# A change to a kernel

A Trainium2 kernel in raw Bass for eight cores. Each change is traced through the code before it is run; then its result is given, and at the end why.

## The inputs

The reference program's inputs, by name, type and shape, before any split over the cores:

~~~text
L0_attn_x: float32 [8, 512, 128]
L0_attn_w_q: float32 [128, 64]
L0_attn_w_k: float32 [128, 64]
L0_attn_w_v1: float32 [128, 64]
L0_attn_w_v2: float32 [64, 128]
L0_ffn_w_gate: int32 [384, 128]
L0_ffn_w_up: int32 [384, 128]
L0_ffn_w_down: int32 [128, 384]
L1_attn_gamma: float32 [128]
L1_attn_beta: float32 [128]
L1_attn_Wq: float32 [128, 1024]
L1_attn_Wv: float32 [128, 1024]
L1_attn_Wr: float32 [128, 1024]
L1_attn_u_bias: float32 [8, 128]
L1_attn_v_bias: float32 [8, 128]
L1_attn_Wout: float32 [1024, 128]
L1_attn_bout: float32 [128]
L1_ffn_w_gate: float32 [352, 128]
L1_ffn_w_up: float32 [352, 128]
L1_ffn_w_down: float32 [128, 352]
L2_attn_w_attn: float32 [128, 384]
L2_attn_w_proj: float32 [128, 128]
L2_attn_embk: float32 [128, 8]
L2_attn_embv: float32 [128, 8]
L2_ffn_w_gate: float32 [352, 128]
L2_ffn_w_up: float32 [352, 128]
L2_ffn_w_down: float32 [128, 352]
L3_attn_Wq_down: float32 [128, 1024]
L3_attn_Wk_down: float32 [128, 1024]
L3_attn_Wv_down: float32 [128, 1024]
L3_attn_Wq_up_c: float32 [64, 4]
L3_attn_Wq_up_e: float32 [64, 4]
L3_attn_Wk_up_c: float32 [64, 4]
L3_attn_Wk_up_e: float32 [64, 4]
L3_attn_Wv_up: float32 [64, 8]
L3_attn_Wc: float32 [128, 128]
L3_ffn_router_w: float32 [128, 8]
L3_ffn_router_b: float32 [8]
L3_ffn_expert_up: float32 [8, 512, 128]
L3_ffn_expert_down: float32 [8, 128, 512]
~~~

## The kernel

This version passes the check below. Parts that the changes do not touch are left out, as marked.

~~~python
from contextlib import ExitStack
import numpy as np
import concourse.bass as bass
from concourse import mybir
F32 = mybir.dt.float32
BF16 = mybir.dt.bfloat16
I32 = mybir.dt.int32
ALU = mybir.AluOpType
ACT = mybir.ActivationFunctionType
AX = mybir.AxisListType
P = 128
D = 128
B, S = 8, 512
NT = S // P
# ... lines 15 to 19 left out
E, FF = 8, 512
FC = FF // P
class Event:
    def __init__(self, scope, name, step=1):
        self.sem, self.step = scope.sem(name), step
    def at(self, n):
        return self.sem, n * self.step
class Slots:
    def __init__(self, scope, name, per):
        self.sem, self.per = scope.sem(name), per
    def at(self, i, n):
        return self.sem, i * self.per + n
# ... lines 32 to 38 left out
class Scope:
    def __init__(self, nc, stack, prefix):
        self.nc, self.stack, self.prefix = nc, stack, prefix
# ... lines 42 to 46 left out
    def sb(self, name, shape, dt=F32):
        return self.stack.enter_context(self.nc.sbuf_tensor(self.prefix + name, shape, dt))
    def ps(self, name, shape, dt=F32):
        return self.stack.enter_context(self.nc.psum_tensor(self.prefix + name, shape, dt))
# ... lines 51 to 53 left out
    def ev(self, name):
        return Event(self, name)
# ... lines 56 to 93 left out
        self.peak, self.scale, self.rscale = [m.sb("q_" + s, [P, n // 16]) for s in ("peak", "scale", "rscale")]
WARMING = 4
HN, HD = 16, 8
ITEMS = HN * NT
# ... lines 98 to 113 left out
def send_terms(eng, dram, parts, made, side, sem):
    whole = dram[:, :]
# ... lines 116 to 127 left out
def layers_0_and_1(nc, w, x_in, kept, x_out):
    H, F = 8, 128
# ... lines 130 to 140 left out
    with ExitStack() as stack:
# ... lines 142 to 158 left out
        low, total, inv = m.sb("low", [P, 2, NT]), m.sb("total", [P, 2, NT]), m.sb("inv", [P, NT])
        prob, probT = m.sb("prob", [P, 3, S]), m.sb("probT", [P, 2, S])
        g_th, g = m.sb("g_th", [P, S]), m.sb("g", [P, 2, S])
# ... lines 162 to 175 left out
        zeros = m.sb("zeros", [P, kept.W])
# ... lines 177 to 187 left out
        pY, pF, pG, pU = [m.ps(n, [P, S]) for n in ("pY", "pF", "pG", "pU")]
        pS, pP = m.ps("pS", [P, 2, S]), m.ps("pP", [P, 2, S])
        x_read = [m.sem(f"x_read{s}") for s in range(B)]
        first_loaded, loaded, pool_set = [m.sem(n) for n in ("first_loaded", "loaded", "pool_set")]
# ... lines 192 to 198 left out
        scored, low_made, exp_made = per("scored", NT), per("low_made", NT), per("exp_made", NT)
        probT_ready, probT_kept, attended = per("probT_ready", NT), per("probT_kept", NT), per("attended", NT)
# ... lines 201 to 255 left out
        with nc.Block() as block:
# ... lines 257 to 351 left out
            def _(dve):
# ... lines 353 to 393 left out
                def attention_out(i):
                    dve.wait_ge(*exp_made.at(i, NT))
                    if i:
                        dve.wait_ge(*s_made.at(i - 1, 1))
                    dve.reciprocal(inv[:, :], total[:, i % 2, :]).then_inc(inv_made.sem, 1)
                    dve.wait_ge(*inv_made.at(i, 1))
                    dve.wait_ge(*attended.at(i, NT))
                    if i:
                        dve.wait_ge(*gated.at(i - 1, 1))
                    dve.tensor_tensor(tokens(s_out[:, :]), tokens(pY[:, :]), inv[:, :].unsqueeze(2).to_broadcast([P, NT, D]), ALU.mult).then_inc(s_made.sem, 1)
# ... lines 404 to 410 left out
                def gate_out(i):
                    dve.wait_ge(*ffn_tanh.at(i, 1))
                    if i >= 2:
                        dve.wait_ge(*gated.at(i - 2, 1))
                    dve.scalar_tensor_tensor(g[:, i % 2, :], g_th[:, :], 1.0, pF[:, :], ALU.add, ALU.mult).then_inc(g_made.sem, 1)
# ... lines 416 to 571 left out
                def inverse(k):
                    dve.wait_ge(*exp1_made.at(k + 1))
                    if k >= 2:
                        dve.wait_ge(*normed.at(k - 1))
                    dve.reciprocal(inv1[:, k % 2, :], total1[:, k % 2, :]).then_inc(inv1_made.sem, 1)
# ... lines 577 to 603 left out
            def _(act):
# ... lines 605 to 620 left out
                def gate(i, c):
                    act.wait_ge(*gate_ready.at(i, c + 1))
                    act.activation(th[:, c % 2, :], pG[:, :], ACT.Tanh).then_inc(gate_tanh.sem, 1)
# ... lines 624 to 730 left out
                def exps1(k):
# ... lines 732 to 736 left out
                    for b in range(GROUP):
                        cut = slice(b * P, (b + 1) * P)
# ... lines 739 to 765 left out
                def keep_mix(k):
                    act.wait_ge(*mixed.at(k + 1))
                    act.activation(mixT[:, :, k * GT:(k + 1) * GT].rearrange("p h t -> p t h"), mix_bank(k).rearrange("p (t h) -> p t h", h=H),
                                   ACT.Identity, bias=betaT[:, :], scale=gammaT[:, :]).then_inc(mix_kept.sem, 1)
# ... lines 770 to 786 left out
                for c in range(HC4):
                    act.wait_ge(*hid1T_ready.at(c + 1))
                    rows_of = min(P, HID4 - c * P)
                    act.copy(hid1T[0:rows_of, c, :], (pG[:, :], pU[:, :], pT)[c][0:rows_of, :]).then_inc(hid1T_kept.sem, 1)
                act.wait_ge(*ffn1_ready.at(1))
                act.activation(g_th[:, :], pF[:, :], ACT.Tanh).then_inc(ffn1_tanh.sem, 1)
            @block.tensor
            def _(pe):
                def scores(i, t):
                    if t >= 2:
                        pe.wait_ge(*exp_made.at(i, t - 1))
                    elif i:
                        pe.wait_ge(*exp_made.at(i - 1, t + 3))
                    n = (t + 1) * P
                    pe.matmul(pS[:, t % 2, 0:n], qT[:, i % 2, t * P:n], xnT[:, i % 2, 0:n], start=True, stop=True)
                    pe.matmul(pS[:, t % 2, t * P:n], identb[:, :], maskb[:, :], start=False, stop=True,
                              skip_group_check=True).then_inc(scored.sem, 1)
                def turn(i, t):
                    pe.wait_ge(*exp_made.at(i, t + 1))
# ... lines 806 to 834 left out
                def attend(i, t):
                    pe.wait_ge(*probT_kept.at(i, t + 1))
                    if t == 0 and i:
                        pe.wait_ge(*s_made.at(i - 1, 1))
                    for u in range(t + 1):
                        last = pe.matmul(pY[:, t * P:(t + 1) * P], probT[:, t % 2, u * P:(u + 1) * P], v[:, i % 2, u, :],
                                         start=(u == 0), stop=(u == t))
                    last.then_inc(attended.sem, 1)
                def gate(i, c):
                    if i == 0 and c == 0:
                        pe.wait_ge(*ffn_made.at(1))
                    if c:
                        pe.wait_ge(*gate_made.at(i, c))
                    else:
                        pe.wait_ge(*q_kept.at(i, 1))
                    pe.matmul(pG[:, :], wg[:, c * P:(c + 1) * P], xnT[:, i % 2, :], start=True, stop=True).then_inc(gate_ready.sem, 1)
# ... lines 851 to 856 left out
                def down(i, t):
                    pe.wait_ge(*h_made.at(i, HC))
                    if t == 0 and i:
                        pe.wait_ge(*g_made.at(i - 1, 1))
                    for c in range(HC):
                        last = pe.matmul(pF[:, t * P:(t + 1) * P], hT[i % 2][:, c, t * P:(t + 1) * P], wd[:, c * D:(c + 1) * D],
                                         start=(c == 0), stop=(c == HC - 1))
                    if t == NT - 1:
                        last.then_inc(ffn_ready.sem, 1)
# ... lines 866 to 912 left out
                def turn_own():
                    pe.wait_ge(*xq_made.at(1))
                    pe.wait_ge(*exp_made.at(B - 1, NT))
# ... lines 916 to 931 left out
                pe.matmul(pY[:, D:2 * D], wqT[:, :], wkT[:, :], start=True, stop=True).then_inc(products_ready.sem, 1)
# ... lines 933 to 1013 left out
                pe.wait_ge(*exp_made.at(B - 1, NT))
# ... lines 1015 to 1124 left out
def layer2(nc, w, kept, x_in, x_out):
    SB, TB = 3, 3
# ... lines 1127 to 1129 left out
    W = kept.W
    straight = kept.straight
    SLOTS = kept.SLOTS
    STEP = S + P
    with ExitStack() as stack:
# ... lines 1135 to 1142 left out
        vz = m.sb("vz", [P, NT, HN, P // 2])
# ... lines 1144 to 1149 left out
        wc = m.sb("wc", [P, D])
# ... lines 1151 to 1157 left out
        nothing = m.sb("nothing", [P, 1])
        low, total, inv, invT = m.sb("low", [P, ITEMS]), m.sb("total", [P, P]), m.sb("inv", [P, P]), m.sb("invT", [P, P])
        prob, probT = m.sb("prob", [P, 3, (NT - 1) * STEP + W]), m.sb("probT", [P, 3, S])
# ... lines 1161 to 1163 left out
        inv_rows, yT = qf, kf
# ... lines 1165 to 1167 left out
        g_th, g_a = [z[:, :].rearrange("p (t d) -> p t d", t=NT) for z in (rest_q, rest_k)]
        pS, pT = m.ps("pS", [P, SB, S]), m.ps("pT", [P, TB, S])
        pY, pA = m.ps("pY", [P, S]), m.ps("pA", [P, S])
        gate_bank = lambda t: (pS[:, 0, :], pS[:, 1, :], pS[:, 2, :], pA[:, :])[t]
        up_bank = lambda t: (pT[:, 1, :], pY[:, :], pT[:, 0, :], pT[:, 2, :])[t]
        out_bank = lambda n: pS[:, (2, 0)[n], :]
# ... lines 1174 to 1176 left out
        def skewed(dram, h):
            whole = straight(dram, h)
            return bass.AP(whole.tensor, whole.offset + 1, [[W + 1, P], [P * W, NT], [1, R]])
        loaded, first_loaded, pool_set, dve_set = [m.sem(n) for n in ("loaded", "first_loaded", "pool_set", "dve_set")]
# ... lines 1181 to 1197 left out
        vz_cleared, v_kept = m.ev("vz_cleared"), m.ev("v_kept")
# ... lines 1199 to 1201 left out
        ffn_ready, g_tanh = m.ev("ffn_ready"), m.ev("g_tanh")
        places_ready, places_kept = m.ev("places_ready"), m.ev("places_kept")
        scored, low_made, exp_made = m.ev("scored"), m.ev("low_made"), m.ev("exp_made")
        far_made = m.ev("far_made")
        probT_ready, attended = m.ev("probT_ready"), m.ev("attended")
# ... lines 1207 to 1209 left out
        inv_spread, yT_made, s_ready = m.ev("inv_spread"), m.ev("yT_made"), m.ev("s_ready")
        chain = m.ev("chain")
        HH = HN // 2
# ... lines 1213 to 1231 left out
        bank_of = {one: r % TB for r, one in enumerate(turns)}
# ... lines 1233 to 1241 left out
        weights = [(last_k[:, :], w["L2_last_k"]), (place_k[:, :], w["L2_place_k"]), (place_last[:, :], w["L2_place_last"]),
                   (place_v[:, :], w["L2_place_v"]), (every_last_v[:, :], w["L2_last_v"][0, 0:HD].partition_broadcast(R)),
# ... lines 1244 to 1250 stand in the diff
                for dst, src in first_weights:
                    sp.dma_start(dst, src).then_inc(first_loaded, 16)
                for dst, src in weights:
                    sp.dma_start(dst, src).then_inc(loaded, 16)
                for side in (qs, ks):
                    sp.dma_start(side[KR6:, :, :].rearrange("p h t -> p (h t)"), w["no_terms"][0, :].partition_broadcast(P - KR6)).then_inc(rows_cleared.sem, 16)
# ... lines 1257 to 1266 left out
                def send_band(k):
                    if k >= SLOTS:
                        sp.wait_ge(*of_head(band_read, k - SLOTS))
                    sp.wait_ge(*exp_made.at(NT * (k + 1)))
                    whole = prob[:, k % 3, :]
# ... lines 1272 to 1305 left out
            def _(pool):
                pool.memset(half[:, :], -0.5).then_inc(pool_set, 1)
                pool.memset(eps[:, :], EPS).then_inc(pool_set, 1)
                pool.memset(q4.half_step[:, :], 0x1FFFFF).then_inc(pool_set, 1)
                pool.memset(place_wide[:, :, :], 0.0).then_inc(pool_set, 1)
                pool.memset(no_b[:, :], 0.0).then_inc(pool_set, 1)
                pool.memset(total[:, :], 1.0).then_inc(pool_set, 1)
                pool.memset(nothing[:, :], 0.0).then_inc(pool_set, 1)
                pool.memset(places[:, :], 0.0).then_inc(pool_set, 1)
                pool.memset(place_vz[:, :, :], 0.0).then_inc(pool_set, 1)
                pool.memset(prob[:, :, 0:P], 0.0).then_inc(pool_set, 1)
# ... lines 1317 to 1326 left out
                for n, (_, j) in enumerate(TERMS):
                    pool.dma_start(places[n * HD:(n + 1) * HD, :], place_p[j][:, :]).then_inc(spread, 16)
                pool.wait_ge(pool_set, 10)
            @block.vector
            def _(dve):
                dve.wait_ge(pool_set, 3)
# ... lines 1333 to 1355 left out
                dve.wait_ge(pool_set, 10)
# ... lines 1357 to 1370 left out
                def lowest(n):
# ... lines 1372 to 1375 left out
                    if t >= 2:
                        start = far[:, t % 2:t % 2 + 1]
                        dve.tensor_reduce(start, pS[:, n % SB, 0:near], AX.X, ALU.min).then_inc(far_made.sem, 1)
# ... lines 1379 to 1384 left out
                def keep(n):
                    dve.wait_ge(*probT_ready.at(n + 1))
                    if n >= 3:
                        dve.wait_ge(*attended.at(n - 2))
                    dve.tensor_copy(probT[:, n % 3, 0:k_of(n)], pT[:, bank_of["item", n], 0:k_of(n)]).then_inc(probT_kept_dve.sem, 1)
# ... lines 1390 to 1402 left out
                dve.wait_ge(*exp_made.at(ITEMS))
                dve.reciprocal(inv[:, :], total[:, :]).then_inc(inv_made.sem, 1)
# ... lines 1405 to 1408 left out
                dve.wait_ge(*g_tanh.at(1))
                out_of = lambda z: z.rearrange("p (t d) -> p t d", t=NT)
                link.then(dve.scalar_tensor_tensor(g_a[:, :, :], g_th[:, :, :], 1.0, out_of(pA[:, :]), ALU.add, ALU.mult))
                dve.wait_ge(*band_attended.at(HN))
                for n in range(2):
                    dve.tensor_tensor(yT[:, n * S // 2:(n + 1) * S // 2], pY[:, n * S // 2:(n + 1) * S // 2], inv_rows[:, n * S // 2:(n + 1) * S // 2], ALU.mult).then_inc(yT_made.sem, 1)
                for n in range(2):
                    mine = slice(n * NT // 2, (n + 1) * NT // 2)
                    dve.wait_ge(*s_ready.at(n + 1))
# ... lines 1418 to 1420 left out
            def _(act):
                act.wait_ge(pool_set, 7)
                act.copy(vz[:, :, :, :], nothing[:, :].to_broadcast([P, NT * HN * P // 2])).then_inc(vz_cleared.sem, 1)
                act.wait_ge(*xT_ready.at(1))
                act.copy(xnT[:, :], pS[:, 0, :]).then_inc(xT_kept.sem, 1)
                act.wait_ge(pool_set, 6)
                act.wait_ge(*made_places.at(2))
                for h in range(LEAD):
                    act.dma_start(place_wide[h * HD:(h + 1) * HD, h, :], place_k[:, :]).then_inc(wide_spread, 16)
                act.wait_ge(*proj_ready.at(1))
                act.copy(qf[:, :], pA[:, :]).then_inc(q_kept.sem, 1)
                act.wait_ge(*q_kept.at(1))
                act.copy(qp[:, 0, :], qf[:, :]).then_inc(q_first.sem, 1)
                act.wait_ge(*proj_ready.at(2))
                act.activation(kf[:, :], pS[:, 2, :], ACT.Identity, bias=minus_last[:, :], scale=-float(np.float32(HD ** -0.5))).then_inc(k_kept.sem, 1)
                act.wait_ge(*k_kept.at(1))
                act.copy(kp[:, 0, :], kf[:, :]).then_inc(k_first.sem, 1)
                def keep_places(h):
# ... lines 1439 to 1441 left out
                    act.copy(by_place[:, h % 2, :, :], pA[:, :].rearrange("p (t r) -> p t r", t=NT)).then_inc(places_kept.sem, 1)
                act.wait_ge(*xqT_ready.at(1))
                act.copy(xqT[:, :], pT[:, 2, :]).then_inc(xqT_kept.sem, 1)
                act.wait_ge(*proj_ready.at(3))
                act.wait_ge(*vz_cleared.at(1))
# ... lines 1447 to 1449 left out
                for t in range(NT):
# ... lines 1451 to 1455 left out
                    act.activation(th[:, t % 2, :], gate_bank(t)[:, 0:HID4], ACT.Tanh, scale=0.5).then_inc(gate_tanh.sem, 1)
                def exps(n):
                    h = n // NT
                    act.wait_ge(*low_made.at(n + 1))
                    if n == 0:
                        act.wait_ge(pool_set, 10)
# ... lines 1462 to 1464 left out
                    act.activation(prob[:, h % 3, at_prob(n):at_prob(n) + k_of(n)], pS[:, n % SB, 0:k_of(n)], ACT.Exp, bias=low[:, n:n + 1], scale=-1.0,
                                   accum_out=total[:, total_at(n):total_at(n) + 1]).then_inc(exp_made.sem, 1)
                def keep(n):
                    act.wait_ge(*probT_ready.at(n + 1))
                    if n >= 3:
                        act.wait_ge(*attended.at(n - 2))
                    act.copy(probT[:, n % 3, 0:k_of(n)], pT[:, bank_of["item", n], 0:k_of(n)]).then_inc(probT_kept_act.sem, 1)
                def keep_band(h):
# ... lines 1473 to 1475 left out
                    act.copy(bandT[:, h % 2, :], pT[:, bank_of["band", h], :]).then_inc(bandT_kept.sem, 1)
                def keep_hidden():
                    for c in range(HC4):
                        act.wait_ge(*hidT_ready.at(c + 1))
                        rows_of = min(P, HID4 - c * P)
                        act.copy(hidT[0:rows_of, c, :], pS[0:rows_of, c, :]).then_inc(hidT_kept.sem, 1)
                def gate():
                    act.wait_ge(*ffn_ready.at(1))
                    act.activation(g_th[:, :, :], pA[:, :].rearrange("p (t d) -> p t d", t=NT), ACT.Tanh, scale=0.5).then_inc(g_tanh.sem, 1)
# ... lines 1485 to 1498 left out
            def _(pe):
# ... lines 1500 to 1514 left out
                def by_places(h):
# ... lines 1516 to 1521 left out
                    for t in range(NT):
                        cut = slice(t * P, (t + 1) * P)
# ... lines 1524 to 1534 left out
                pe.wait_ge(pool_set, 6)
# ... lines 1536 to 1551 left out
                def scores(n):
                    h, t, k = n // NT, n % NT, k_of(n)
                    if n >= SB:
                        pe.wait_ge(*exp_made.at(n - SB + 1))
                    pe.matmul(pS[:, n % SB, 0:k], qs[:, h, t * P:k], ks[:, h, 0:k], start=True, stop=True)
                    pe.matmul(pS[:, n % SB, t * P:k], identb[:, :], maskb[:, :], start=False, stop=True,
                              skip_group_check=True).then_inc(scored.sem, 1)
                def turn(n):
                    pe.wait_ge(*exp_made.at(n + 1))
# ... lines 1561 to 1565 left out
                def attend(n):
                    h, t = n // NT, n % NT
                    kept_wait(pe, n)
                    for u in range(t + 1):
                        last = pe.matmul(pY[half_rows(h), t * P:(t + 1) * P], vz[:, u, h, :], probT[:, n % 3, u * P:(u + 1) * P],
                                         start=False, stop=True, skip_group_check=True)
                    last.then_inc(attended.sem, 1)
# ... lines 1573 to 1578 left out
                def attend_band(h):
# ... lines 1580 to 1582 left out
                    pe.matmul(pY[half_rows(h), :], place_vz[:, h, :], bandT[:, h % 2, :], start=False, stop=True,
                              skip_group_check=True).then_inc(band_attended.sem, 1)
                def turn_hidden():
                    pe.wait_ge(*exp_made.at(ITEMS))
# ... lines 1587 to 1593 left out
                def down():
                    pe.wait_ge(*hidT_kept.at(HC4))
                    for t in range(NT):
                        for c in range(HC4):
                            rows_of = min(P, HID4 - c * P)
                            last = pe.matmul(pA[:, t * D:(t + 1) * D], hidT[0:rows_of, c, t * P:(t + 1) * P], wd[0:rows_of, c, :],
                                             start=(c == 0), stop=(c == HC4 - 1))
                    last.then_inc(ffn_ready.sem, 1)
                def turn_inverse():
                    pe.wait_ge(*inv_made.at(1))
                    pe.transpose(pS[:, 0, 0:P], inv[:, :], ident[:, :]).then_inc(invT_ready.sem, 1)
# ... lines 1605 to 1611 left out
                for n in range(ITEMS + NT * LAG + 3):
# ... lines 1613 to 1627 left out
                    if 0 <= n - 5 < ITEMS:
                        attend(n - 5)
                    if (n - 3) % NT == 3 and 0 <= (n - 3) // NT - LAG < HN:
                        attend_band((n - 3) // NT - LAG)
                for n in range(2):
                    pe.wait_ge(*yT_made.at(n + 1))
                    for t in range(n * NT // 2, (n + 1) * NT // 2):
                        last = pe.matmul(out_bank(n)[:, t * P:(t + 1) * P], yT[:, t * P:(t + 1) * P], wc[:, :], start=True, stop=True)
                    last.then_inc(s_ready.sem, 1)
def layer3(nc, w, kept, x_in, x_out, result, result_sent):
    PIECES = 3
# ... lines 1639 to 1648 stand in the diff
        half, eps, table_out = m.sb("half", [P, NT]), m.sb("eps", [P, NT]), m.sb("table_out", [P, 1])
        stat, mv, rstd = m.sb("stat", [P, NT, 6]), m.sb("mv", [P, NT, 2]), m.sb("rstd", [P, NT])
        xn, xnT = m.sb("xn", [P, NT, D]), m.sb("xnT", [P, S])
# ... lines 1652 to 1662 stand in the diff
        hid = m.sb("hid", [P, 2, FC, S])
        acc, g_th, g_a = m.sb("acc", [P, NT, D]), m.sb("g_th", [P, NT, D]), m.sb("g_a", [P, NT, D])
# ... lines 1665 to 1674 stand in the diff
        terms_read = [m.sem(f"terms_read{c}") for c in range(CHUNKS)]
        stats_made = m.ev("stats_made")
        centred, rstd_made, xn_made = m.ev("centred"), m.ev("rstd_made"), m.ev("xn_made")
# ... lines 1678 to 1680 left out
        q_full, k_full, q_first, k_first, q_split, k_split = [m.ev(n) for n in ("q_full", "k_full", "q_first", "k_first", "q_split", "k_split")]
        vz_cleared, v_kept = m.ev("vz_cleared"), m.ev("v_kept")
        scored, low_made = m.ev("scored"), m.ev("low_made")
# ... lines 1684 to 1700 stand in the diff
            moe += [("up", e, c) for c in range(FC)] + [("down", e - 1, t) for t in range(NT)]
        first, last_of = 4 * FC, len(moe) - 2 * FC - 1
        plan = [("route", 0, 0)] + moe[:first]
# ... lines 1704 to 1710 left out
        with nc.Block() as block:
            @block.sync
            def _(sp):
# ... lines 1714 to 1727 left out
                for n in range(2):
                    mine = slice(n * NT // 2, (n + 1) * NT // 2)
                    sp.wait_ge(*x_made.at(n + 1))
                    sp.dma_start(result.rearrange("(t p) d -> p t d", p=P)[:, mine, :], x_out[:, mine, :]).then_inc(result_sent, 16)
                sp.wait_ge(result_sent, 16 * 2)
            @block.gpsimd
            def _(pool):
# ... lines 1735 to 1743 stand in the diff
                    pool.wait_ge(*rstd_made.at(1))
# ... lines 1745 to 1753 stand in the diff
                    for t in range(NT):
                        last = dve.bn_stats(stat[:, t, :], x_in[:, t, :])
                    last.then_inc(stats_made.sem, 1)
# ... lines 1757 to 1779 left out
                dve.tensor_reduce(ltop[:, :], lg_sum[:, :, :], AX.X, ALU.max, negate=True).then_inc(lg_top.sem, 1)
# ... lines 1781 to 1800 left out
                def add_expert(e):
                    dve.wait_ge(*down_ready.at(e + 1))
                    if e:
                        dve.wait_ge(*added.at(e))
                    for t in range(NT):
                        part, share = down_bank(e)[:, t * D:(t + 1) * D], comb[:, t, e:e + 1]
                        if e == 0:
                            last = dve.tensor_scalar(acc[:, t, :], part, share, None, ALU.mult)
                        else:
                            last = dve.scalar_tensor_tensor(acc[:, t, :], part, share, acc[:, t, :], ALU.mult, ALU.add)
                    last.then_inc(added.sem, 1)
                dve.wait_ge(pool_set, 4)
                for kind, n, part in plan:
                    if kind == "route":
                        route()
                    if kind == "score":
                        dve.wait_ge(*scored.at(n + 1))
                        dve.tensor_reduce(low[:, n:n + 1], score_bank(n)[:, 0:k_of(n)], AX.X, ALU.min).then_inc(low_made.sem, 1)
                    if kind == "turn_low":
                        dve.wait_ge(*lowT_ready.at(1))
                        split3(dve, link, X[5][0:ITEMS, 0:P], [z[:, :] for z in lowp], rest_low[:, :])
# ... lines 1822 to 1851 stand in the diff
                    link.then(dve.scalar_tensor_tensor(g_a[:, mine, :], g_a[:, mine, :], 0.5, out_bank(n).rearrange("p (t d) -> p t d", t=NT)[:, mine, :], ALU.mult, ALU.mult))
# ... lines 1853 to 1860 stand in the diff
                act.copy(qp[:, 0, :], qf[:, :]).then_inc(q_first.sem, 1)
                act.wait_ge(*lg_top.at(1))
                for t in range(NT):
                    last = act.activation(lg[:, t, :], lg_sum[:, t, :], ACT.Exp, bias=ltop[:, t:t + 1], accum_out=lsum[:, t:t + 1])
                last.then_inc(lg_exp.sem, 1)
                act.activation(table_out[:, :], half[:, 0:1], ACT.Gelu)
# ... lines 1867 to 1876 stand in the diff
                    act.wait_ge(*up_ready.at(n + 1))
# ... lines 1878 to 1899 stand in the diff
                    pe.matmul(X[4], weff[:, 4, :], weff[:, 0:4, :].rearrange("p n d -> p (n d)"), start=True, stop=True)
                pe.wait_ge(first_loaded, 16)
                pe.wait_ge(*xn_made.at(1))
                for t in range(NT):
                    last = pe.transpose(X[2][:, t * P:(t + 1) * P], xn[:, t, :], ident[:, :])
                last.then_inc(xT_ready.sem, 1)
                pe.wait_ge(*xT_kept.at(1))
                for n, bank in enumerate((0, 1, 3, 2)):
                    pe.matmul(X[bank], weff[:, n, :], xnT[:, :], start=True, stop=True).then_inc(proj_ready.sem, 1)
                    if n == 1:
                        for t in range(NT):
                            last = pe.matmul(pY[:, 0, t * E:(t + 1) * E], xnT[:, t * P:(t + 1) * P], rw[:, :], start=True, stop=True)
# ... lines 1912 to 1915 left out
                def scores(n):
# ... lines 1917 to 1927 left out
                    pe.matmul(score_bank(n)[:, t * P:k], identb[:, :], maskb[:, :], start=False, stop=True,
                              skip_group_check=True).then_inc(scored.sem, 1)
                def up(e, c):
# ... lines 1931 to 1937 left out
                    pe.matmul(up_bank(n), wup[:, e, c * P:(c + 1) * P], xnT[:, :], start=True, stop=True).then_inc(up_ready.sem, 1)
                def down(e, t):
                    if t == 0:
                        pe.wait_ge(*hid_made.at((e + 1) * FC))
                        if e >= 2:
                            pe.wait_ge(*added.at(e - 1))
                    if e == 0 and t == 0:
                        pe.wait_ge(down_loaded, 16)
                    for c in range(FC):
                        last = pe.matmul(down_bank(e)[:, t * D:(t + 1) * D], hid[:, e % 2, c, t * P:(t + 1) * P], wdown[:, e * FC + c, :],
                                         start=(c == 0), stop=(c == FC - 1))
                    if t == NT - 1:
                        last.then_inc(down_ready.sem, 1)
                def turn_low():
                    pe.wait_ge(*low_made.at(ITEMS))
                    pe.transpose(X[5][:, 0:P], low[:, :], ident[:, :]).then_inc(lowT_ready.sem, 1)
# ... lines 1954 to 1962 left out
                place_of = (0, S, 2 * S, S + 3 * P)
                def scores_by_key(h):
                    if h == 1:
                        pe.wait_ge(*added.at(E - 1))
                    for piece, tiles in enumerate(((0,), (1, 3), (2,))):
                        if h >= 2:
                            pe.wait_ge(*exp_made.at(PIECES * (h - 2) + piece + 1))
                        for u in tiles:
                            at = place_of[u] - piece * S
                            bank = X[h % 2 * PIECES + piece]
# ... lines 1973 to 2005 stand in the diff
    out = {}
    keep = lambda *names: out.update({n: a[n] for n in names})
    t = lambda z: np.ascontiguousarray(z.T)
    pad = lambda z: np.concatenate([z, np.zeros((HID4P - HID4, D), z.dtype)])
# ... lines 2010 to 2013 left out
    out["no_terms"] = np.zeros((1, HN * S), mybir.dt.np(BF16))
    out["ident"] = np.eye(P, dtype=np.float32)
    out["identb"] = np.eye(P).astype(mybir.dt.np(BF16))
# ... lines 2017 to 2029 left out
    H = P // 16
    head, slot = np.arange(H * B)[:, None] // B, np.arange(H * B)[:, None] % B
# ... lines 2032 to 2035 left out
    out["L1_place"] = np.concatenate([slot == col, np.float32(-BIG) * other]).astype(np.float32)
    out["L1_own_token"] = np.ascontiguousarray(np.tile(1 - other, (1, S * H // P)))
    keep("L2_attn_w_attn", "L2_attn_w_proj", "L2_ffn_w_down")
    ek, ev = a["L2_attn_embk"], a["L2_attn_embv"]
    out["L2_last_k"] = np.tile(ek[-1], HN).reshape(D, 1)
    out["L2_place_k"] = np.ascontiguousarray(ek[::-1].T)
    out["L2_place_last"] = ek[-1].reshape(HD, 1)
    out["L2_last_v"] = np.tile(ev[-1], HN).reshape(1, D)
    out["L2_place_v"] = np.ascontiguousarray(ev[::-1])
    out["L2_wg"], out["L2_wu"] = pad(a["L2_ffn_w_gate"]), pad(a["L2_ffn_w_up"])
    row, tile, c = np.arange(P)[:, None, None], np.arange(NT)[None, :, None], np.arange(P)[None, None, :]
# ... lines 2047 to 2053 stand in the diff
    ang = np.concatenate([ang, ang], axis=-1)
    cos, sin = np.ones((S, HD), np.float32), np.zeros((S, HD), np.float32)
    cos[:, 4:], sin[:, 4:] = np.cos(ang), np.sin(ang)
    cos, sin = np.tile(cos.T, (HN, 1)), np.tile(sin.T, (HN, 1))
    neg = np.float32(-1 / np.sqrt(HD))
# ... lines 2059 to 2061 left out
    out["L3_rb"] = a["L3_ffn_router_b"].reshape(1, 8)
    out["L3_earlier"] = np.ascontiguousarray(np.broadcast_to(np.tril(np.ones((8, 8), np.float32), -1), (P, 8, 8)))
    out["L3_upT"] = np.ascontiguousarray(a["L3_ffn_expert_up"].transpose(2, 0, 1))
# ... lines 2065 to 2071 stand in the diff
    spread = lambda z: np.ascontiguousarray(np.broadcast_to(z.astype(np.float32), (P, P // 16, B)))
    return {"x0": np.concatenate([x[core:], x[:core]]).reshape(B * S, D),
            "L1_is_own": spread((slot >= 1) & (core + slot >= B)),
            "L1_is_next": spread((slot >= 2) & (core + slot < B))}
class Kept:
    def __init__(self, nc, stack, early):
        sb = lambda until, name, shape: until.enter_context(nc.sbuf_tensor(name, shape, F32))
        self.x_after_1, self.x_after_2, self.x_after_3 = [sb(stack, f"x_after_{n}", [P, NT, D]) for n in (1, 2, 3)]
        self.hT = sb(stack, "hT", [P, HC4, S])
        self.ffn2 = ffn_views(self.hT)
        self.gates = sb(stack, "gates", [P, 2, S])
# ... lines 2083 to 2085 left out
        self.x_all = sb(early, "x_all", [P, B, NT, D])
        self.x_own = sb(early, "x_own", [P, NT, D])
        self.hT_all, self.hT_first = sb(early, "hT_all", [P, S * B]), sb(early, "hT_first", [P, 2, S])
# ... lines 2089 to 2095 stand in the diff
        return dram[slot % self.SLOTS, :].rearrange("(t p c) -> p t c", t=NT, c=self.W)
def build(nc, w, result):
    result_sent = nc.alloc_semaphore(name="result_sent")
    with ExitStack() as stack:
        with ExitStack() as early:
            kept = Kept(nc, stack, early)
            layers_0_and_1(nc, w, w["x0"], kept, kept.x_after_1)
        kept.for_layer3(nc, stack)
        layer2(nc, w, kept, kept.x_after_1, kept.x_after_2)
        layer3(nc, w, kept, kept.x_after_2, kept.x_after_3, result, result_sent)
# ... lines 2106 to 2117 left out
~~~

## The check

Each version is built for the chip and then run in the instruction-level simulator with its race detector on. The run must end, and the outputs must be finite and agree with the reference within bounds. A version can fail by a data race, a semaphore race, a deadlock, NaN or inf, wrong values, a read of memory that it has not written, or a refusal by the build. The simulator fills memory that was never written with NaN and refuses most reads of bytes that still belong to an earlier tile. The race detector takes semaphore waits and drains, with what follows from them, as order. Queue order serves between TensorE's matmuls and transposes, except in the row-tile case below; on another engine it does not order a compute instruction's write after an earlier compute instruction's read, whatever the distance. It also counts as data races, when nothing orders them, two engines on one PSUM bank and 32-partition quadrant, reads included; two matmuls from different row tiles of one tiling mode into one bank and quadrant; and two Pool instructions in which different Q7 cores both read or both write the same 16 partitions, the cores being counted from each operand's start partition. A wait on an engine's compute instruction covers its earlier compute instructions. Most reads of SBUF or PSUM bytes last written under another tensor's name are refused, padding included.

## Change 1, to the kernel above

~~~diff
--- before.py
+++ after.py
@@ -1244,7 +1244,7 @@
                    (identb[:, :], w["identb"]), (maskb[:, :], w["maskb"]), (spread_t[:, :, :], w["spread_t"]), (wc[:, :], w["L2_attn_w_proj"])]
         weights3 = [(kept.wup[:, e, :], w["L3_upT"][:, e, :]) for e in range(E)] + [(kept.rw[:, :], w["L3_ffn_router_w"]),
                     (kept.rb[:, :], w["L3_rb"][0, :].partition_broadcast(P)), (kept.earlier[:, :, :], w["L3_earlier"]),
-                    (kept.gather[:, :], w["gather"]), (kept.wc3[:, :], w["L3_attn_Wc"])]
+                    (kept.gather[:, :], w["gather"]), (kept.wc3[:, :, :], w["L3_wc_rows"])]
         with nc.Block() as block:
             @block.sync
             def _(sp):
@@ -1639,10 +1639,12 @@
     with ExitStack() as stack:
         m = Scope(nc, stack, "d_")
         ident, identb, maskb = m.sb("ident", [P, P]), m.sb("identb", [P, P], BF16), m.sb("maskb", [P, P], BF16)
-        HH = HN // 2
-        vz = m.sb("vz", [P, NT * 2 * HH * P])
+        BANKS, SIDE, TURNED = 2, 4, 6
+        CW = P // SIDE
+        bank_of, slot_of = lambda h: h // (2 * SIDE), lambda h: h // SIDE % 2
+        side_rows = lambda h: slice(h % SIDE * CW, (h % SIDE + 1) * CW)
+        vz = m.sb("vz", [P, NT, HN, CW])
         wup, weff, wc, rw, rb, earlier, gather = kept.wup, kept.weff, kept.wc3, kept.rw, kept.rb, kept.earlier, kept.gather
-        v_at = lambda u, h: vz[:, (u * HN + h) * P:(u * HN + h + 1) * P]
         cosq, sinq, cosk, sink = [m.sb(n, [P, S]) for n in ("cosq", "sinq", "cosk", "sink")]
         lg_sum, wdown = m.sb("lg_sum", [P, NT, E]), m.sb("wdown", [P, E * FC, D])
         nothing = m.sb("nothing", [P, 1])
@@ -1652,11 +1654,11 @@
         rot_a, rot_b, qf, kf, rest_q, rest_k = [m.sb(n, [P, S]) for n in ("rot_a", "rot_b", "qf", "kf", "rest_q", "rest_k")]
         qp, kp = m.sb("qp", [P, 3, S], BF16), m.sb("kp", [P, 3, S], BF16)
         qs, ks = kept.qs, kept.ks
-        sums = m.sb("sums", [P, S])
         low, rest_low = m.sb("low", [P, P]), m.sb("rest_low", [ITEMS, P])
         lowp = [m.sb(f"lowp{j}", [ITEMS, P], BF16) for j in range(3)]
-        probT = m.sb("probT", [P, 3, 3 * S])
-        y_kept, yT = m.sb("y_kept", [P, S]), m.sb("yT", [P, S])
+        KEYS = 2 * S + 2 * P
+        probT = m.sb("probT", [P, TURNED, KEYS])
+        y_kept, inv, yT = m.sb("y_kept", [P, BANKS, S]), m.sb("inv", [P, S]), m.sb("yT", [P, BANKS, S])
         lg, pr, comb = [m.sb(n, [P, NT, E]) for n in ("lg", "pr", "comb")]
         ltop, lsum, linv = m.sb("ltop", [P, NT]), m.sb("lsum", [P, NT]), m.sb("linv", [P, NT])
         more, same, rank = m.sb("more", [P, NT, E, E]), m.sb("same", [P, NT, E, E]), m.sb("rank", [P, NT, E])
@@ -1665,10 +1667,10 @@
         pX, pY = m.ps("pX", [P, 6, S]), m.ps("pY", [P, 2, S])
         X = [pX[:, n, :] for n in range(6)]
         up_bank = lambda n: X[n % 3]
-        down_bank = lambda e: X[3 + e % 2]
+        down_bank = lambda e: X[3 + e % 2] if e < E - 1 else pY[:, 1, :]
         score_bank = lambda n: (X[5], pY[:, 0, :], pY[:, 1, :])[n % 3]
         spread_bank = lambda t: (X[0], X[1], X[2], X[5])[t]
-        out_bank = lambda n: (X[3], pY[:, 0, :])[n]
+        out_bank = lambda n: X[3 + n]
         q_dram, k_dram = [nc.dram_tensor(f"d_{n}", (KR6, HN * S), BF16).ap() for n in ("q_terms", "k_terms")]
         loaded, pool_set = m.sem("loaded"), m.sem("pool_set")
         q_sent, k_sent = m.sem("q_sent"), m.sem("k_sent")
@@ -1684,17 +1686,20 @@
         lowT_ready, low_split, low_sent = m.ev("lowT_ready"), m.ev("low_split"), m.sem("low_sent")
         scored_by_key, exp_made, attended = m.ev("scored_by_key"), m.ev("exp_made"), m.ev("attended")
         first_loaded, down_loaded = m.sem("first_loaded"), m.sem("down_loaded")
-        halves_kept = m.ev("halves_kept")
-        sums_made, sums_spread, yT_made, s_ready = m.ev("sums_made"), m.ev("sums_spread"), m.ev("yT_made"), m.ev("s_ready")
+        early_kept, late_kept = m.ev("early_kept"), m.ev("late_kept")
+        early_spread, early_inverted, early_made = m.ev("early_spread"), m.ev("early_inverted"), m.ev("early_made")
+        sums_spread, inverted, yT_made, s_ready = m.ev("sums_spread"), m.ev("inverted"), m.ev("yT_made"), m.ev("s_ready")
         lg_ready, lg_top, lg_exp = m.ev("lg_ready"), m.ev("lg_top"), m.ev("lg_exp")
         up_ready, hid_made = m.ev("up_ready"), m.ev("hid_made")
         down_ready, added = m.ev("down_ready"), m.ev("added")
         g_tanh = m.ev("g_tanh")
         chain, x_made = m.ev("chain"), m.ev("x_made")
-        def v_columns(half_of, width, column, step):
-            whole = vz[:, :]
-            return bass.AP(whole.tensor, whole.offset + half_of * HH * P + column,
-                           [list(whole.ap[0]), [2 * HH * P, NT], [P + step, HH], [1, width]])
+        def v_columns(slot, column, width):
+            whole = vz[:, :, :, :]
+            return bass.AP(whole.tensor, whole.offset + slot * SIDE * CW + column,
+                           [list(whole.ap[0]), [2 * SIDE * CW, NT * BANKS], [CW, SIDE], [1, width]])
+        def v_made(slot):
+            return X[5].rearrange("p (z s g d) -> p z s g d", s=2, g=SIDE, d=HD)[:, :, slot, :, :]
         k_of = lambda n: (n % NT + 1) * P
         moe = [("up", e, c) for e in range(2) for c in range(FC)] + [("down", 0, t) for t in range(NT)]
         for e in range(2, E):
@@ -1735,9 +1740,8 @@
                 pool.memset(half[:, :], -0.5).then_inc(pool_set, 1)
                 pool.memset(eps[:, :], EPS).then_inc(pool_set, 1)
                 pool.memset(low[:, ITEMS:], 0.0).then_inc(pool_set, 1)
-                pool.memset(sums[:, :], 0.0).then_inc(pool_set, 1)
                 pool.memset(nothing[:, :], 0.0).then_inc(pool_set, 1)
-                pool.wait_ge(pool_set, 5)
+                pool.wait_ge(pool_set, 4)
                 def roots():
                     pool.wait_ge(*centred.at(1))
                     pool.tensor_tensor(rstd[:, :], mv[:, :, 1], eps[:, :], ALU.add).then_inc(rstd_made.sem, 1)
@@ -1745,9 +1749,9 @@
                     pool.tensor_tensor(rstd[:, :], rstd[:, :], half[:, :], ALU.pow).then_inc(rstd_made.sem, 1)
                 roots()
                 pool.wait_ge(*vz_cleared.at(1))
-                for half_of in range(2):
-                    pool.memset(v_columns(half_of, 1, HH * HD if half_of == 0 else 0, 1), 1.0).then_inc(pool_set, 1)
-                pool.wait_ge(pool_set, 7)
+                for slot in range(2):
+                    pool.memset(v_columns(slot, 2 * HD + slot, 1), 1.0).then_inc(pool_set, 1)
+                pool.wait_ge(pool_set, 6)
             @block.vector
             def _(dve):
                 def normalise():
@@ -1822,30 +1826,36 @@
                         dve.sem_inc(low_split.sem, 1)
                     if kind == "down" and part == NT - 1:
                         add_expert(n)
-                dve.wait_ge(*attended.at(HH))
-                dve.reciprocal(sums[HH * HD:HH * HD + HH, :], pY[HH * HD:HH * HD + HH, 0, :])
-                dve.wait_ge(*attended.at(HN))
-                def inverse(t):
-                    cut = slice(t * P, (t + 1) * P)
-                    dve.reciprocal(sums[0:HH, cut], pY[0:HH, 1, cut]).then_inc(sums_made.sem, 1)
-                def attention_out(t):
-                    cut = slice(t * P, (t + 1) * P)
-                    dve.wait_ge(*halves_kept.at(2))
-                    dve.wait_ge(*sums_spread.at(t + 1))
-                    dve.tensor_tensor(yT[:, cut], y_kept[:, cut], spread_bank(t)[:, cut], ALU.mult).then_inc(yT_made.sem, 1)
                 def gate_out():
                     dve.wait_ge(*g_tanh.at(1))
                     link.then(dve.scalar_tensor_tensor(g_a[:, :, :], g_th[:, :, :], 1.0, acc[:, :, :], ALU.add, ALU.mult))
+                def early_bank():
+                    dve.wait_ge(*attended.at(2 * NT))
+                    dve.tensor_copy(y_kept[:, 0, :], pY[:, 0, :]).then_inc(early_kept.sem, 1)
+                    dve.wait_ge(*early_spread.at(1))
+                    dve.reciprocal(inv[:, :], pY[:, 0, :]).then_inc(early_inverted.sem, 1)
+                    dve.wait_ge(*early_inverted.at(1))
+                    dve.tensor_tensor(yT[:, 0, :], y_kept[:, 0, :], inv[:, :], ALU.mult).then_inc(early_made.sem, 1)
+                def inverse(t):
+                    cut = slice(t * P, (t + 1) * P)
+                    dve.wait_ge(*sums_spread.at(t + 1))
+                    dve.reciprocal(inv[:, cut], spread_bank(t)[:, cut]).then_inc(inverted.sem, 1)
+                def attention_out(t):
+                    cut = slice(t * P, (t + 1) * P)
+                    dve.wait_ge(*inverted.at(t + 1))
+                    dve.tensor_tensor(yT[:, 1, cut], y_kept[:, 1, cut], inv[:, cut], ALU.mult).then_inc(yT_made.sem, 1)
+                add_expert(E - 1)
+                gate_out()
+                early_bank()
+                dve.wait_ge(*early_made.at(1))
                 inverse(0)
                 inverse(1)
+                attention_out(0)
                 inverse(2)
+                attention_out(1)
                 inverse(3)
-                add_expert(E - 1)
-                attention_out(0)
-                attention_out(1)
                 attention_out(2)
                 attention_out(3)
-                gate_out()
                 for n in range(2):
                     mine = slice(n * NT // 2, (n + 1) * NT // 2)
                     dve.wait_ge(*s_ready.at(n + 1))
@@ -1853,8 +1863,8 @@
                     dve.tensor_tensor(x_out[:, mine, :], g_a[:, mine, :], x_in[:, mine, :], ALU.add).then_inc(x_made.sem, 1)
             @block.scalar
             def _(act):
-                act.wait_ge(pool_set, 5)
-                act.copy(vz[:, :], nothing[:, :].to_broadcast([P, NT * 2 * HH * P])).then_inc(vz_cleared.sem, 1)
+                act.wait_ge(pool_set, 4)
+                act.copy(vz[:, :, :, :], nothing[:, :].to_broadcast([P, NT * HN * CW])).then_inc(vz_cleared.sem, 1)
                 act.wait_ge(*xT_ready.at(1))
                 act.copy(xnT[:, :], X[2]).then_inc(xT_kept.sem, 1)
                 act.wait_ge(*q_full.at(1))
@@ -1867,10 +1877,10 @@
                 act.wait_ge(*k_full.at(1))
                 act.copy(kp[:, 0, :], kf[:, :]).then_inc(k_first.sem, 1)
                 act.wait_ge(*proj_ready.at(5))
-                act.wait_ge(pool_set, 7)
+                act.wait_ge(pool_set, 6)
                 act.wait_ge(*vz_cleared.at(1))
-                for half_of in range(2):
-                    last = act.copy(v_columns(half_of, HD, half_of * HH * HD, HD), X[5].rearrange("p (t g h d) -> p t g h d", t=NT, g=2, d=HD)[:, :, half_of, :, :])
+                for slot in range(2):
+                    last = act.copy(v_columns(slot, slot * HD, HD), v_made(slot))
                 last.then_inc(v_kept.sem, 1)
                 for n in range(E * FC):
                     e, c = n // FC, n % FC
@@ -1878,22 +1888,24 @@
                     if e >= 2 and c == 0:
                         act.wait_ge(*down_ready.at(e - 1))
                     act.activation(hid[:, e % 2, c, :], up_bank(n), ACT.Gelu).then_inc(hid_made.sem, 1)
-                def keep_half(half_of):
-                    mine = slice(half_of * HH * HD, (half_of + 1) * HH * HD)
-                    act.wait_ge(*attended.at(HH * (half_of + 1)))
-                    act.copy(y_kept[mine, :], pY[mine, half_of, :]).then_inc(halves_kept.sem, 1)
+                def keep_late(t):
+                    cut = slice(t * P, (t + 1) * P)
+                    act.wait_ge(*attended.at(3 * NT + t + 1))
+                    act.copy(y_kept[:, 1, cut], pY[:, 1, cut]).then_inc(late_kept.sem, 1)
+                def gate():
+                    act.wait_ge(*added.at(E))
+                    act.activation(g_th[:, :, :], acc[:, :, :], ACT.Tanh, scale=0.5).then_inc(g_tanh.sem, 1)
                 for h in range(HN):
-                    if h == HH + 2:
-                        keep_half(0)
-                    if h >= 3:
-                        act.wait_ge(*attended.at(h - 2))
+                    if h == SIDE:
+                        gate()
+                    if h >= TURNED:
+                        act.wait_ge(*attended.at(NT * ((h - TURNED) // SIDE + 1)))
                     for piece in range(PIECES):
                         act.wait_ge(*scored_by_key.at(PIECES * h + piece + 1))
                         width = S if piece < 2 else 2 * P
-                        act.activation(probT[:, h % 3, piece * S:piece * S + width], X[h % 2 * PIECES + piece][:, 0:width], ACT.Exp, scale=-1.0).then_inc(exp_made.sem, 1)
-                keep_half(1)
-                act.wait_ge(*added.at(E))
-                act.activation(g_th[:, :, :], acc[:, :, :], ACT.Tanh, scale=0.5).then_inc(g_tanh.sem, 1)
+                        act.activation(probT[:, h % TURNED, piece * S:piece * S + width], X[h % 2 * PIECES + piece][:, 0:width], ACT.Exp, scale=-1.0).then_inc(exp_made.sem, 1)
+                for t in range(NT):
+                    keep_late(t)
             @block.tensor
             def _(pe):
                 for _ in range(WARMING - 1):
@@ -1973,33 +1985,59 @@
                             pe.matmul(bank[:, at:at + S - u * P], ks[:, h, u * P:(u + 1) * P], qs[:, h, u * P:S], start=True, stop=True)
                             last = pe.matmul(bank[:, at:at + P], maskb[:, :], identb[:, :], start=False, stop=True, skip_group_check=True)
                         last.then_inc(scored_by_key.sem, 1)
-                def attend(h):
-                    pe.wait_ge(*exp_made.at(PIECES * (h + 1)))
-                    for u in range(NT):
-                        at = place_of[u]
-                        last = pe.matmul(pY[:, h // HH, u * P:S], v_at(u, h), probT[:, h % 3, at:at + S - u * P],
-                                         start=(h % HH == 0 and u == 0), stop=(h % HH == HH - 1 and u == NT - 1),
-                                         skip_group_check=True)
+                def attend(j, u):
+                    at = place_of[u]
+                    for h in range(j * SIDE, (j + 1) * SIDE):
+                        last = pe.matmul(pY[side_rows(h), bank_of(h), u * P:S], vz[:, u, h, :], probT[:, h % TURNED, at:at + S - u * P],
+                                         start=(slot_of(h) == 0 and u == 0), stop=(slot_of(h) == 1 and u == NT - 1),
+                                         tile_position=(0, side_rows(h).start), skip_group_check=True)
                     last.then_inc(attended.sem, 1)
+                def spread_early():
+                    pe.wait_ge(*early_kept.at(1))
+                    pe.matmul(pY[:, 0, :], gather[:, :], y_kept[:, 0, :], start=True, stop=True).then_inc(early_spread.sem, 1)
+                def spread_sums(t):
+                    cut = slice(t * P, (t + 1) * P)
+                    pe.wait_ge(*late_kept.at(t + 1))
+                    pe.matmul(spread_bank(t)[:, cut], gather[:, :], y_kept[:, 1, cut], start=True, stop=True).then_inc(sums_spread.sem, 1)
                 pe.wait_ge(*hid_made.at(E * FC))
                 pe.wait_ge(low_sent, 48)
-                for h in range(HN + 1):
-                    if h < HN:
-                        scores_by_key(h)
-                    if h:
-                        attend(h - 1)
-                for t in range(4):
+                scores_by_key(0)
+                scores_by_key(1)
+                for t in range(NT):
                     down(E - 1, t)
-                for t in range(NT):
-                    cut = slice(t * P, (t + 1) * P)
-                    if t + 4 < NT:
-                        down(E - 1, t + 4)
-                    pe.wait_ge(*sums_made.at(t + 1))
-                    pe.matmul(spread_bank(t)[:, cut], gather[:, :], sums[:, cut], start=True, stop=True).then_inc(sums_spread.sem, 1)
+                scores_by_key(2)
+                scores_by_key(3)
+                for j in range(NT):
+                    more = j + 1 < NT
+                    if more:
+                        scores_by_key(SIDE * (j + 1))
+                        scores_by_key(SIDE * (j + 1) + 1)
+                    pe.wait_ge(*exp_made.at(PIECES * SIDE * (j + 1)))
+                    if j == 2:
+                        pe.wait_ge(*added.at(E))
+                    attend(j, 0)
+                    if more:
+                        scores_by_key(SIDE * (j + 1) + 2)
+                    attend(j, 1)
+                    if not more:
+                        spread_sums(0)
+                    attend(j, 2)
+                    if not more:
+                        spread_sums(1)
+                    attend(j, 3)
+                    if more:
+                        scores_by_key(SIDE * (j + 1) + 3)
+                    if j == 2:
+                        spread_early()
+                spread_sums(2)
+                spread_sums(3)
+                pe.wait_ge(*early_made.at(1))
                 for n in range(2):
                     for t in range(n * NT // 2, (n + 1) * NT // 2):
+                        cut = slice(t * P, (t + 1) * P)
+                        pe.matmul(out_bank(n)[:, cut], yT[:, 0, cut], wc[:, 0, :], start=True, stop=False)
                         pe.wait_ge(*yT_made.at(t + 1))
-                        last = pe.matmul(out_bank(n)[:, t * P:(t + 1) * P], yT[:, t * P:(t + 1) * P], wc[:, :], start=True, stop=True)
+                        last = pe.matmul(out_bank(n)[:, cut], yT[:, 1, cut], wc[:, 1, :], start=False, stop=True)
                     last.then_inc(s_ready.sem, 1)
 def host_arrays(inputs):
     a = {k: np.ascontiguousarray(v) for k, v in inputs.items()}
@@ -2047,7 +2085,7 @@
     out["spread_t"] = (row == tile * 32 + c // HD).astype(np.float32)
     for n in ("q", "k", "v"):
         out[f"L3_W{n}T"] = np.ascontiguousarray(a[f"L3_attn_W{n}_down"].reshape(D, 8, 2, 64).transpose(2, 3, 1, 0).reshape(P, 8, D))
-    for n in ("Wq_up_c", "Wq_up_e", "Wk_up_c", "Wk_up_e", "Wv_up", "Wc"):
+    for n in ("Wq_up_c", "Wq_up_e", "Wk_up_c", "Wk_up_e", "Wv_up"):
         out[f"L3_attn_{n}"] = a[f"L3_attn_{n}"]
     inv_freq = (1.0 / np.float32(10000.0) ** (np.arange(0, 4, 2, dtype=np.float32) / np.float32(4))).astype(np.float32)
     ang = (np.arange(S, dtype=np.float32)[:, None] * inv_freq[None, :]).astype(np.float32)
@@ -2065,7 +2103,15 @@
     out["L3_downT"] = np.ascontiguousarray(a["L3_ffn_expert_down"].transpose(2, 0, 1).reshape(4, P, 8, D).transpose(1, 2, 0, 3).reshape(P, 32, D))
     out["L3_minus"] = np.full((3, HN * S), -1, mybir.dt.np(BF16))
     r, c = np.arange(P)[:, None], np.arange(P)[None, :]
-    out["gather"] = (((r < 8) & (c >= 64) & ((c - 64) // HD == r)) | ((r >= 64) & (c < 64) & (c // HD == r - 64))).astype(np.float32)
+    side, inner = r // 32, r % 32
+    out["gather"] = ((c // 32 == side) & ((inner == 16) & ((c % 32 < HD) | (c % 32 == 16) | (c % 32 > 17)) | (inner == 17) & ((c % 32 // HD == 1) | (c % 32 == 17)))).astype(np.float32)
+    row = np.arange(P)
+    wc_rows = np.zeros((P, 2, D), np.float32)
+    for bank in range(2):
+        for slot in range(2):
+            mine = row[row % 32 // HD == slot]
+            wc_rows[mine, bank, :] = a["L3_attn_Wc"][(bank * 8 + slot * 4 + mine // 32) * HD + mine % HD]
+    out["L3_wc_rows"] = wc_rows
     return out
 def core_arrays(x, core):
     slot = np.arange(B)
@@ -2089,7 +2135,7 @@
         self.ln_dram = nc.dram_tensor("ln_rows", (S * B, D), F32).ap()
     def for_layer3(self, nc, stack):
         sb = lambda until, name, shape: until.enter_context(nc.sbuf_tensor(name, shape, F32))
-        self.wup, self.wc3, self.rw, self.rb = sb(stack, "wup", [P, E, FF]), sb(stack, "wc3", [P, D]), sb(stack, "rw3", [P, E]), sb(stack, "rb3", [P, E])
+        self.wup, self.wc3, self.rw, self.rb = sb(stack, "wup", [P, E, FF]), sb(stack, "wc3", [P, 2, D]), sb(stack, "rw3", [P, E]), sb(stack, "rb3", [P, E])
         self.earlier, self.gather = sb(stack, "earlier3", [P, E, E]), sb(stack, "gather3", [P, P])
         self.qs, self.ks = [stack.enter_context(nc.sbuf_tensor(name, [P, HN, S], BF16)) for name in ("q_terms", "k_terms")]
     def straight(self, dram, slot):
~~~

### Trace

1. The hunks, in order.
- The `weights3` entry loads `kept.wc3[:, :, :]` from `L3_wc_rows`.
- Layer 3 names: `vz` becomes [P, NT, HN, 32], and `bank_of`, `slot_of`, `side_rows` are new.
- `sums` goes. `probT` becomes 6 slots of 1280 columns. `y_kept` and `yT` get two banks, and `inv` is new.
- `down_bank(7)` becomes pY bank 1. `out_bank` becomes X[3] and X[4].
- Events: `early_*`, `late_kept` and `inverted` are new. `v_columns` is rewritten and `v_made` is new.
- Pool: one memset fewer, and the ones columns are one per slot. The counts become 4 and 6.
- DVE tail: the last expert and gate, `early_bank`, then inverses and products per tile.
- ACT: `vz` copies, `keep_late(t)`, `gate()` at head 4, and `probT` reuse by 6.
- PE tail: `attend(j, u)` on 32-column tiles, `spread_early`, `spread_sums`, and an output product over two banks.
- Host: `gather` and `L3_wc_rows`. `for_layer3`: `wc3` is [P, 2, D].

2. Layout of `vz`. Is each head's block complete before use? ACT clears all of it (4·16·32 = 2048 elements). Pool then sets column 16+slot after `vz_cleared`, over 8 blocks × 4 heads. ACT writes columns slot·8..+8 after `pool_set` 6. The (z, s, g, d) view of X[5] has 8·2·4·8 = 512 elements, and head = bank·8 + slot·4 + g within each tile. Head 5 is slot 1, side 1 and offset 160, which matches 128+32. Pool's increments are half, eps, low, nothing = 4, plus two = 6. This closes.

3. Widths. `place_of` = 0, 512, 1024, 896. Piece 1 fills 512..1024 with tiles 1 and 3, and piece 2 fills 1024..1280. KEYS = 1280, so every column that `attend` reads is written by an exp. For space, `vz` falls from 32 KiB to 8 KiB and `probT` grows from 18 to 30 KiB. The net change is not growth, even with about 4.5 KiB for the second banks of `y_kept`, `yT` and `wc3`.

4. Accumulation. `attend(0, 0)` has start=True on each of four quadrants of bank 0, all 512 columns. j = 1 adds slot 1 with start=False; its zero columns leave slot 0's rows alone. The Trainium skill's PSUM page makes the zero region bank × written quadrant, so the four starts do not clear one another. All tiles use row position 0 with K = 128, so no two row tiles meet. j = 2 and j = 3 repeat this in bank 1.

5. Could the new order deadlock? PE issues scores 0 and 1 (the latter waits `added` 7), then `down(7, t)`, then scores 2 and 3. ACT exps 0..3, then `gate()` waits `added` 8, which `add_expert(7)` gives after `down_ready` 8. Scores 4 and 5 need the exps of heads 2 and 3.
- Head 6 on ACT waits `attended` 4, given by `attend(0, 3)`, which precedes scores 8 on PE.
- Head 10 waits NT·2 = 8, and `attend(1, 3)` precedes scores 12, which need head 10's exp.
- Head 14 waits 12, given before PE waits for exp 48 at j = 3.
- `spread_early` waits `early_kept`, for which DVE needs `attended` 8 and `g_tanh`; both are met earlier.
No cycle.

6. `probT` reuse. Head 6 overwrites head 0, and head 9 overwrites head 3, both with `attended` 4. Head 10 overwrites head 4 with 8. Head 14 overwrites head 8 with 12. Closed by `NT * ((h - TURNED) // SIDE + 1)`.

7. `down_bank(7)` in pY bank 1. The earlier users are score banks, whose reads end with `low_made`. `low_sent` is waited before this tail. Before `attend(2, 0)` PE waits `added.at(E)`, so DVE's reads of that bank are over.

8. Bank 0 early path. DVE copies pY bank 0 after `attended` 8, while PE writes bank 1 in j = 2; the banks differ. `spread_early` overwrites bank 0 after `early_kept`. The reciprocal waits `early_spread`, and the product waits `early_inverted`. `inverse(0)` overwrites `inv` only after `early_made`. Closed.

9. Late path in pY bank 1. The read is:
`act.wait_ge(*attended.at(3 * NT + t + 1))`
`act.copy(y_kept[:, 1, cut], pY[:, 1, cut])`.
For t = 0 ACT waits 13, which is `attend(3, 0)`'s increment. Columns 0..128 are final then, because tile u only writes columns u·128 and up. The values are right, but which PE instruction comes next? In j = 3, `more` is False, so `attend(3, 0)` is followed directly by `attend(3, 1)`. That call writes `pY[side_rows(h), bank_of(h), u * P:S]`, which is bank 1, columns 128..512, over all four quadrants.

10. Does anything order `keep_late(0)` against `attend(3, 1)`? `attend` contains no wait. The first PE wait on `late_kept` is in `spread_sums(0)`, issued after `attend(3, 1)`. ACT's wait of 13 does not cover the increment to 14. ACT is free by then, since PE waited for all 48 exps before `attend(3, 0)` and only the copies remain on ACT. The read of bank 1 by ACT and the four matmuls into bank 1 are therefore unordered.

11. Do disjoint columns save it? No. The PSUM page says a different address in the same bank × quadrant still collides, and that collisions raise an error. The check also counts that pairing as a data race.

12. Later trips. `keep_late(1)` waits 14 and reads columns 128..256. PE may run `attend(3, 2)` once `late_kept` is 1, while `keep_late(1)` is in progress, so the same conflict recurs. `keep_late(2)` waits 15; PE's `spread_sums(1)` waits only `late_kept` 2, so `attend(3, 3)` conflicts as well. `keep_late(3)` has no later writer.

13. Remaining places. `spread_sums(t)` writes X[0], X[1], X[2] and X[5], one bank each, after all exps. DVE's reads wait `sums_spread`. `out_bank` X[3] and X[4] were last read by the exps of head 15, already waited. Each has one DVE reader after its own `s_ready`. `gather` gives every one of the 32 columns per side exactly one source row: 16 for c < 8, 16 and above 17; 17 for 8..15 and 17. No reciprocal of zero arises. `wc_rows` maps bank·8 + slot·4 + side to the head, matching `v_made`, and rows above 15 are zero.

14. Weighing. The arithmetic, the layout and the waits for reuse all close. What remains is ACT's `keep_late(0..2)` reading pY bank 1 beside PE's `attend(3, 1..3)` writing it in the same quadrants, with no semaphore between them. It holds on every schedule as a missing order, and no deadlock or NaN precedes it. The expected report is a PSUM bank conflict between the ACT copy and a matmul.

Verdict before the run: it fails with a data race (chance of passing: 5 in 100).

### Result

The version failed with a data race.

~~~text
PsumBankConflict: PSUM bank conflict (core 0): Activation READ(d_pY) and the earlier PE WRITE(d_pY) both use PSUM bank 7, partitions 0-31, and nothing orders them: the earlier instruction is PE instruction #1908 and engine Activation is only synchronized with PE instructions through #1907.
Prior Instruction I-6231 :  PE Matmult out=[dt.float32@d_pY_set+640:[[1024, 32], [1, 384]]] in=[dt.float32@d_probT_set+512:[[7680, 128], [1, 384]], dt.float32@d_vz_set+896:[[2048, 128], [1, 32]]] start_tensor_calc=False stop_tensor_calc=False tile_size=(128, 32) tile_position=(0, 0) 
Current Instruction I-5564 : ACT TensorCopy wait:S[d_attended]>=13 out=[dt.float32@d_y_kept_set+512:[[1024, 128], [1, 128]]] in=[dt.float32@d_pY_set+512:[[1024, 128], [1, 128]]]  update:S[d_late_kept]++1
~~~

## Trying a fix

Steps 9, 10 and 12 found this fault: #1908, writing 384 columns, is `attend(3, 1)`; the ACT copy waits `d_attended` 13 and is ordered only through #1907. PE needs `late_kept` `u` before `attend(3, u)`; ACT waiting for 16 would deadlock with `spread_sums(0)`.

~~~diff
--- before.py
+++ after.py
@@ -1988,4 +1988,6 @@
                 def attend(j, u):
                     at = place_of[u]
+                    if j == NT - 1 and u:
+                        pe.wait_ge(*late_kept.at(u))
                     for h in range(j * SIDE, (j + 1) * SIDE):
                         last = pe.matmul(pY[side_rows(h), bank_of(h), u * P:S], vz[:, u, h, :], probT[:, h % TURNED, at:at + S - u * P],
~~~

`keep_late(u - 1)` now ends before `attend(3, u)` writes bank 1, for all three conflicting pairs. No cycle follows: ACT's copies wait for `attended` 13 to 16, each given before PE waits for that copy, and head 15's exp needs only 12. No count or space changes. What remains is a second fault hidden behind the first, in the early path, the sum spreading or the two-bank output product; by the printed waits these close. Chance of passing: 88 in 100.

The patched version passed the check.

The run confirms that the added wait orders all three pairs of copy and later `attend`, and no second fault showed; the patched version was not run on a chip. It cures the fault. It gives up the overlap of each of the first three late copies with the next `attend(3, u)`, which the bank rule forbids, and keeps the per-tile copies and the places of the spreads.

## Why change 1 failed

Two engines may not use one PSUM bank and 32-partition quadrant unordered, even at disjoint columns; so say the check text and the Trainium skill's PSUM page. Before the change, `keep_half(1)` waited for `attended.at(HH * 2)`, after the last write by `attend`, and `keep_half(0)` read bank 0 while PE had moved to bank 1.

A chip would be exposed too: that page says such a pair, when it overlaps in time, raises `PSUM_COLLISION` and mostly gives the reader wrong data. Whether these accesses would overlap was not run.

The trace in hindsight. Steps 9 to 11 decided it: the per-tile wait against an `attend` without one, with the bank rule closing the escape through disjoint columns.

Step 12's further pairs, `keep_late(1)` with `attend(3, 2)` and `keep_late(2)` with `attend(3, 3)`, are not named by the message but follow from the same lines. The patched version orders them too, since each later `attend` of the last group waits for the copy before it. Step 7 leans on left-out score and `low_sent` lines. The passing run gives no sign of trouble in the `probT` reuse, the order without a cycle, `gather` or `wc_rows`, whose lines it keeps.

To carry over. When a whole-bank PSUM evacuation is split into per-tile copies that start on per-tile semaphore counts, check which matmuls the tensor queue can issue before the copy has ended and whether one writes the same bank and quadrant, even at other columns. If one does, make that matmul wait for the copy, move one of the two to another bank, or raise the copies' wait; if it is raised, check that no wait on the copies stands before the matmuls they now need.
